# A change to a kernel

A Trainium2 kernel in Tile for eight cores. Each change is traced through the code before it is run; then its result is given, and at the end why.

## The inputs

From the reference program:

~~~python
kernel_name = 'mk_cond_seq_d1_seqx_r2_d9c5c8'
~~~

The reference program's inputs, by name, type and shape, before any split over the cores:

~~~text
x: bfloat16 [2, 2048, 512]
cond_1024: bfloat16 [2, 512]
L0_cond_Wc: bfloat16 [512, 3072]
L0_cond_bc: bfloat16 [3072]
L0_cond_Wq: bfloat16 [512, 512]
L0_cond_bq: bfloat16 [512]
L0_cond_Wk: bfloat16 [512, 512]
L0_cond_bk: bfloat16 [512]
L0_cond_Wv: bfloat16 [512, 512]
L0_cond_bv: bfloat16 [512]
L0_cond_Wo: bfloat16 [512, 512]
L0_cond_bo: bfloat16 [512]
L0_cond_W1: bfloat16 [512, 2048]
L0_cond_b1: bfloat16 [2048]
L0_cond_W2: bfloat16 [2048, 512]
L0_cond_b2: bfloat16 [512]
~~~

## The kernel

This version passes the check below.

~~~python
import contextlib
from concourse import bass, mybir
from concourse.libnrt import (
    TRN2_NUM_CORES_PER_NODE,
    PhysicalAddress,
    get_dma_mask_from_physical,
    logical_to_physical_core_id,
)
from concourse.kernels.custom_comms.operand import DstId, remote_transfer
BF = mybir.dt.bfloat16
F32 = mybir.dt.float32
ALU = mybir.AluOpType
AF = mybir.ActivationFunctionType
ET = mybir.EngineType
NODE = TRN2_NUM_CORES_PER_NODE
GROUPS = [list(range(8))]
S = 2048
H = 512
EPS = 1e-5
QB = 512
NQB = S // QB
NCH = 4
PSUM = bass.MemoryType.PSUM
def input_shard_spec():
    return {}
def _phys(arm, rank):
    node_id_4 = arm.node_id_4
    lg = arm.logical % NODE
    return logical_to_physical_core_id(lg - lg % 8 + rank, node_id_4 & 1, trn_type="TRN2")
def _pick(ps, pd, taken, n):
    free = get_dma_mask_from_physical(ps, pd) & ~taken
    mine = [e for e in range(16) if free >> e & 1][:n]
    assert len(mine) == n, (ps, pd, hex(free))
    return sum(1 << e for e in mine)
def kernel(tc, ins, outs):
    nc = tc.nc
    out = outs[0]
    ins = {k: v[(slice(None),) * len(v.shape)] for k, v in ins.items()}
    x = ins["x"].rearrange("b s f -> (b s) f")
    Wc, bc = ins["L0_cond_Wc"], ins["L0_cond_bc"]
    cond = ins["cond_1024"]
    Wq, Wk, Wv, Wo = (ins["L0_cond_W" + n] for n in "qkvo")
    bq, bk, bv, bo = (ins["L0_cond_b" + n] for n in "qkvo")
    W1, b1, W2, b2 = (ins["L0_cond_" + n] for n in ("W1", "b1", "W2", "b2"))
    pid = nc.sync.partition_id()
    bat = nc.sync.snap(pid // 4)
    grp = nc.sync.snap(pid % 4)
    es = contextlib.ExitStack()
    with es:
        es.enter_context(tc.manual_schedule(engines={ET.PE, ET.Activation, ET.SP}))
        cst = es.enter_context(tc.tile_pool(name="cst", bufs=1))
        sm = es.enter_context(tc.tile_pool(name="sm", bufs=6))
        pp = es.enter_context(tc.tile_pool(name="pp", bufs=6))
        yp = es.enter_context(tc.tile_pool(name="yp", bufs=2))
        ps_s = es.enter_context(tc.tile_pool(name="ps_s", bufs=3, space=PSUM))
        ps_a = es.enter_context(tc.tile_pool(name="ps_a", bufs=1, space=PSUM))
        ps_m = es.enter_context(tc.tile_pool(name="ps_m", bufs=1, space=PSUM))
        early = contextlib.ExitStack()
        def T(shape, dt, name):
            return cst.tile(shape, dt, name=name)
        def mm(o, l, r, a, z, **kw):
            nc.tensor.matmul(o, l, r, start=a, stop=z, **kw)
        def bank(shape, dt):
            return ps_m.tile(shape, dt, name="ps")
        kT = [T([128, 512], BF, f"kT{c}") for c in range(NCH)]
        kS = [T([128, 512], BF, f"kS{c}") for c in range(NCH)]
        qT = [T([128, 512], BF, f"qT{c}") for c in range(NCH)]
        qS = [T([128, 512], BF, f"qS{c}") for c in range(NCH)]
        va = [T([128, 4, 4, 33], BF, f"va{c}") for c in range(NCH)]
        xnT = [T([128, 4, 512], BF, f"xnT{c}") for c in range(NCH)]
        wcg = T([128, 4, 4 * H], BF, "wcg")
        wo = T([128, 4, H], BF, "wo")
        w1 = T([128, 4, 2048], BF, "w1")
        w2 = T([128, 16, H], BF, "w2")
        b1T = T([128, 16], BF, "b1T")
        bcT = T([128, 24], BF, "bcT")
        bcast = T([128, 4, H], BF, "bcast")
        xo = T([128, NQB, H], BF, "xo")
        gath = T([128, NQB, 8, H], BF, "gath")
        yall = T([128, NQB, 4, 128], BF, "yall")
        bqkv = T([128, 3], BF, "bqkv")
        wmk = T([128, 4, 192], BF, "wmk")
        wmq = T([128, 4, 192], BF, "wmq")
        wmv = T([128, 4, 128], BF, "wmv")
        cT = T([128, 4], BF, "cT")
        xs = early.enter_context(tc.tile_pool(name="xs", bufs=10))
        ea = early.enter_context(tc.tile_pool(name="ea", bufs=1))
        xw = early.enter_context(tc.tile_pool(name="xw", bufs=4))
        wca = ea.tile([128, 4, 1024], BF, name="wca")
        wqkv = [ea.tile([128, 4, 128], BF, name=f"w{n}") for n in "qkv"]
        Wcv = Wc.rearrange("(k p) n -> p k n", p=128)
        bcv = bc.rearrange("(j p) -> p j", p=128)
        nc.scalar.dma_start(out=wca[:], in_=Wcv[:, :, 0:1024])
        nc.sync.dma_start(out=cT[:], in_=cond[bass.ds(bat, 1), :].rearrange("o (k p) -> p (o k)", p=128))
        xt = {}
        def load_x(t):
            xt[t] = xs.tile([128, H], BF, name="xx")
            nc.sync.dma_start(out=xt[t][:], in_=x[bass.ds(bat * S + t * 128, 128), :])
        def load_w(i, W):
            nc.sync.dma_start(out=wqkv[i][:], in_=W.rearrange("(k p) n -> p k n", p=128)[:, :, bass.ds(grp * 128, 128)])
        for t in range(4):
            load_x(t)
        nc.scalar.dma_start(out=bcT[:, 0:8], in_=bcv[:, 0:8])
        load_w(1, Wk)
        load_w(0, Wq)
        load_w(2, Wv)
        for i, bb in ((1, bk), (0, bq), (2, bv)):
            nc.sync.dma_start(out=bqkv[:, i:i + 1], in_=bb[bass.ds(grp * 128, 128)].unsqueeze(1))
        ident = T([128, 128], BF, "ident")
        nc.gpsimd.memset(ident[:], 0.0)
        nc.gpsimd.affine_select(out=ident[:], in_=ident[:], compare_op=ALU.not_equal, fill=1.0,
                                base=0, pattern=[[-1, 128]], channel_multiplier=1)
        mhalf = T([128, 4], F32, "mhalf")
        nc.gpsimd.memset(mhalf[:], -0.5)
        for c in range(NCH):
            nc.gpsimd.memset(va[c][:, :, :, 32:33], 1.0)
        warm = T([128, 512], BF, "warm")
        nc.vector.memset(warm[:], 0.0)
        def warmup(n):
            ps = bank([128, 512], F32)
            for _ in range(n):
                mm(ps[:], warm[:, 0:128], warm[:], True, True)
        ec = T([128, 4], F32, "ec")
        nc.scalar.activation(ec[:], cT[:], AF.Exp, scale=-1.0)
        nc.vector.tensor_scalar_add(ec[:], ec[:], 1.0)
        rc = T([128, 4], F32, "rc")
        nc.vector.reciprocal(rc[:], ec[:])
        sT = T([128, 4], BF, "sT")
        nc.vector.tensor_mul(sT[:], rc[:], cT[:])
        c6T = T([128, 24], F32, "c6T")
        def cond_cols(j0, j1, w, wo_):
            ps = bank([128, 512], F32)
            for j in range(j0, j1):
                for k in range(4):
                    mm(ps[:, j - j0:j - j0 + 1], w[:, k, j * 128 - wo_:(j + 1) * 128 - wo_], sT[:, k:k + 1], k == 0, k == 3)
            nc.vector.tensor_add(c6T[:, j0:j1], ps[:, 0:j1 - j0], bcT[:, j0:j1])
        def stats(src, mv):
            st = sm.tile([128, 6], F32, name="st")
            nc.vector.bn_stats(st[:], src)
            nc.vector.bn_aggr(mv, st[:])
        def rstd(mv, rs, n):
            ve = sm.tile([128, 4], F32, name="ve")
            nc.vector.tensor_scalar_add(ve[:, 0:n], mv, EPS)
            nc.gpsimd.tensor_tensor(rs, ve[:, 0:n], mhalf[:, 0:n], op=ALU.pow)
        xnt = {}
        def ln1(t0, n, eng):
            mv = sm.tile([128, 4, 2], F32, name="mv")
            rs = sm.tile([128, 4], F32, name="rs")
            for i in range(n):
                stats(xt[t0 + i][:], mv[:, i])
            rstd(mv[:, 0:n, 1], rs[:, 0:n], n)
            for i in range(n):
                xnt[t0 + i] = xw.tile([128, H], BF, name="xn")
                eng.tensor_scalar(xnt[t0 + i][:], xt[t0 + i][:], mv[:, i, 0:1], rs[:, i:i + 1],
                                  op0=ALU.subtract, op1=ALU.mult)
        def transposes(pt, t0):
            for i in range(2):
                for k in range(4):
                    nc.tensor.transpose(pt[:, k, i * 128:(i + 1) * 128], xnt[t0 + i][:, k * 128:(k + 1) * 128], ident[:])
        warmup(24)
        ln1(0, 2, nc.vector)
        cond_cols(0, 8, wca, 0)
        sc1 = T([128, 4], F32, "sc1")
        nc.vector.tensor_scalar_add(sc1[:], c6T[:, 4:8], 1.0)
        shb = T([128, 4], BF, "shb")
        nc.vector.tensor_copy(shb[:], c6T[:, 0:4])
        ln1(2, 2, nc.vector)
        pt0 = ps_s.tile([128, 2, 4, 256], BF, name="sp")
        transposes(pt0[:, 0], 0)
        nc.scalar.activation(xnT[0][:, :, 0:256], pt0[:, 0], AF.Copy)
        psb = bank([128, 512], F32)
        for i in (1, 0, 2):
            for k in range(4):
                mm(psb[:, i:i + 1], wqkv[i][:, k], shb[:, k:k + 1], k == 0, k == 3)
        cqkv = T([128, 3], F32, "cqkv")
        for k in range(4):
            nc.vector.tensor_scalar_mul(wmk[:, k, 0:128], wqkv[1][:, k], sc1[:, k:k + 1])
        for k in range(4):
            nc.gpsimd.tensor_scalar_mul(wmq[:, k, 0:128], wqkv[0][:, k], sc1[:, k:k + 1])
        transposes(pt0[:, 1], 2)
        nc.vector.tensor_copy(xnT[0][:, :, 256:512], pt0[:, 1])
        nc.vector.tensor_add(cqkv[:], psb[:, 0:3], bqkv[:])
        nc.vector.tensor_copy(wmk[:, :, 128:192], wmk[:, :, 0:64])
        nc.gpsimd.tensor_copy(wmq[:, :, 128:192], wmq[:, :, 0:64])
        for k in range(4):
            nc.gpsimd.tensor_scalar_mul(wmv[:, k], wqkv[2][:, k], sc1[:, k:k + 1])
        for t in range(4, 8):
            load_x(t)
        ln1(4, 2, nc.gpsimd)
        def proj(ps, w, o, c):
            for k in range(4):
                mm(ps, w[:, k, o:o + 128], xnT[c][:, k], k == 0, k == 3)
        pkq = ps_s.tile([128, 2, 512], F32, name="sp")
        proj(pkq[:, 0], wmk, 0, 0)
        proj(pkq[:, 1], wmq, 0, 0)
        nc.vector.tensor_scalar_add(kT[0][:], pkq[:, 0], cqkv[:, 1:2])
        nc.scalar.activation(qT[0][:], pkq[:, 1], AF.Identity, bias=cqkv[:, 0:1])
        def v_proj(c):
            ps = bank([128, 4, 128], F32)
            for t in range(4):
                for k in range(4):
                    mm(ps[:, t], xnT[c][:, k, t * 128:(t + 1) * 128], wmv[:, k], k == 0, k == 3)
            nc.vector.tensor_copy(va[c][:, :, :, 0:32], ps[:].rearrange("p t (h d) -> p t h d", h=4))
        def chunk_T(c, h):
            pt = bank([128, 4, 256], BF)
            transposes(pt, c * 4 + 2 * h)
            nc.vector.tensor_copy(xnT[c][:, :, h * 256:(h + 1) * 256], pt[:])
        def dup(dst, src):
            nc.sync.dma_start(out=dst[64:128, :], in_=src[0:64, :])
            nc.sync.dma_start(out=dst[0:64, :], in_=src[64:128, :])
        def chunk_K(c):
            ps = bank([128, 512], F32)
            proj(ps[:], wmk, 0, c)
            nc.vector.tensor_scalar_add(kT[c][:], ps[:], cqkv[:, 1:2])
            dup(kS[c], kT[c])
        def chunk_Q(c):
            ps = bank([128, 512], F32)
            proj(ps[:], wmq, 0, c)
            nc.vector.tensor_scalar_add(qT[c][:], ps[:], cqkv[:, 0:1])
            dup(qS[c], qT[c])
        seq = [(0, pr, 4 * c + 2 * d, c == 0 and d == 0, d == 1, c) for c in range(4) for pr in range(2) for d in range(2)]
        seq += [(q, pr, 2 * d, d == 0, d == 7, None) for q in range(1, NQB) for pr in range(2) for d in range(8)]
        seq = [(q, pr, kt, kt == 0 or (c is not None and kt % 4 == 0), last, c) for q, pr, kt, _, last, c in seq]
        NIT = len(seq)
        slots = {}
        ptl = {}
        accs = {}
        accS = [T([128, 4, 2, 33], F32, f"accS{p}") for p in range(2)]
        ys = {}
        def qk(j):
            q, pr, kt, _, _, _ = seq[j]
            a = ps_s.tile([128, 2, 512], F32, name="sp")
            b = yield_slot = None
            slots[j] = [a, None]
            return a
        def qk_mm(tile_, q, pr, kt, odd, plain):
            own = (pr == 0) != odd or plain
            if plain:
                base = pr * 64
            else:
                base = 64 if odd else 0
            k_, q_ = (kT, qT) if own else (kS, qS)
            for h in range(2):
                r = base + h * 32
                mm(tile_[:, h], k_[kt // 4][r:r + 32, (kt % 4) * 128:(kt % 4 + 1) * 128], q_[q][r:r + 32, :], True, True,
                   tile_position=(r, 0))
        def emit_qk(j):
            q, pr, kt, _, _, _ = seq[j]
            plain = j == 0
            a = ps_s.tile([128, 2, 512], F32, name="sp")
            b = ps_s.tile([128, 2, 512], F32, name="sp")
            qk_mm(a, q, pr, kt, False, plain)
            qk_mm(b, q, pr, kt + 1, True, plain)
            slots[j] = [a, b]
        def emit_exp(j, i):
            p = pp.tile([128, 2, 512], BF, name="p")
            nc.scalar.activation(p[:], slots[j][i][:], AF.Exp, scale=1.0 / 32.0)
            ptl[j, i] = p
        def emit_pv(j):
            q, pr, kt0, first, last, c = seq[j]
            if first:
                accs[0] = ps_a.tile([128, 4, 2, 33], F32, name="acc")
            acc = accs[0]
            for i in range(2):
                kt = kt0 + i
                p = ptl.pop((j, i))
                for h in range(2):
                    for s in range(4):
                        mm(acc[:, s, h], p[:, h, s * 128:(s + 1) * 128], va[kt // 4][:, kt % 4, pr * 2 + h],
                           first and i == 0 and h == 0 and s == 0, last and i == 1, skip_group_check=True)
            if not last:
                return
            if q not in ys:
                ys[q] = yp.tile([128, 4, 4, 32], BF, name="y")
            y = ys[q]
            src = acc
            if c is not None:
                if c == 0:
                    nc.vector.tensor_copy(accS[pr][:], acc[:])
                else:
                    nc.vector.tensor_add(accS[pr][:], acc[:], accS[pr][:])
                if c < 3:
                    return
                src = accS[pr]
            rl = sm.tile([128, 4, 2, 1], F32, name="rl")
            nc.vector.reciprocal(rl[:], src[:, :, :, 32:33])
            nc.vector.tensor_mul(y[:, :, pr * 2:pr * 2 + 2], src[:, :, :, 0:32], rl[:].broadcast_to([128, 4, 2, 32]))
        st = {}
        def y_T(q):
            pt = bank([128, 4, 128], BF)
            for s in range(4):
                nc.tensor.transpose(pt[:, s], ys[q][:, s].rearrange("p h d -> p (h d)"), ident[:])
            yT = yp.tile([128, 4, 128], BF, name="yT")
            nc.vector.tensor_scalar_add(yT[:], pt[:], cqkv[:, 2:3])
            exchange(q, yT)
        def exchange(q, yT):
            tcc = st["cc"]
            arr = tcc.sems[q]
            for arm in tc.SwitchCoreId([ET.Pool], n=4 * NODE):
                rank = arm.logical % 8
                me = arm.pa.phys
                taken = 0
                trs = []
                for s in range(4):
                    pd = _phys(arm, rank // 4 * 4 + s)
                    m = _pick(me, pd, taken, 4)
                    taken |= m
                    pa = PhysicalAddress.from_phys(pd)
                    trs.append(remote_transfer(dst_ids=[DstId(rid=arm.pa.rid, pnc=pa.pnc)], dma_engine_mask=m,
                                               remote_sem=arr.sem, src=yT[:, s], dst=yall[:, q, rank % 4]))
                tcc.remote_dma_fused(trs)
            tcc.wait_inc(arr, 16, acquire=[yall[:, q]])
        def gather(q, ot):
            tcc = st["cc"]
            arr = tcc.sems[4 + q]
            for arm in tc.SwitchCoreId([ET.Pool], n=4 * NODE):
                rank = arm.logical % 8
                pd = _phys(arm, 0)
                m = _pick(arm.pa.phys, pd, 0, 8)
                pa = PhysicalAddress.from_phys(pd)
                tcc.remote_dma_fused([remote_transfer(dst_ids=[DstId(rid=arm.pa.rid, pnc=pa.pnc)], dma_engine_mask=m,
                                                      remote_sem=arr.sem, src=ot[:], dst=gath[:, q, rank])])
                if rank == 0:
                    tcc.wait_inc(arr, 64, acquire=[gath[:, q]])
            for b in range(2):
                nc.sync.dma_start(out=out[b, q * QB:(q + 1) * QB, :].rearrange("(s p) f -> p s f", p=128),
                                  in_=gath[:, q, b * 4:b * 4 + 4])
        def mlp(q):
            d = {}
            wk = st["wk"]
            def wo_mm():
                ps = bank([128, 512], F32)
                for g in range(4):
                    mm(ps[:], yall[:, q, g], wo[:, g], g == 0, g == 3)
                x1 = d["x1"] = wk.tile([128, H], F32, name="x1")
                nc.vector.tensor_add(x1[:], ps[:], xo[:, q])
                mv = sm.tile([128, 4, 2], F32, name="mv")
                rs = sm.tile([128, 4], F32, name="rs")
                stats(x1[:], mv[:, 0])
                rstd(mv[:, 0:1, 1], rs[:, 0:1], 1)
                xn = d["xn"] = wk.tile([128, H], BF, name="xn2")
                nc.vector.tensor_scalar(xn[:], x1[:], mv[:, 0, 0:1], rs[:, 0:1], op0=ALU.subtract, op1=ALU.mult)
                nc.vector.tensor_add(x1[:], x1[:], gbias[:, 1])
            def tr():
                xn = d["xn"]
                pt = bank([128, 4, 128], BF)
                for k in range(4):
                    nc.tensor.transpose(pt[:, k], xn[:, k * 128:(k + 1) * 128], ident[:])
                xm = d["xm"] = wk.tile([128, 4, 128], BF, name="xm")
                for k in range(4):
                    nc.vector.tensor_scalar(xm[:, k], pt[:, k], st["sc2"][:, k:k + 1], c6T[:, 12 + k:13 + k],
                                            op0=ALU.mult, op1=ALU.add)
                d["hb"] = wk.tile([128, 16, 128], F32, name="hb")
            def w1_mm(m4):
                ph = bank([128, 4, 128], F32)
                for mmi in range(4):
                    m = m4 * 4 + mmi
                    for k in range(4):
                        mm(ph[:, mmi], w1[:, k, m * 128:(m + 1) * 128], d["xm"][:, k], k == 0, k == 3)
                nc.vector.tensor_tensor(d["hb"][:, m4 * 4:m4 * 4 + 4], ph[:],
                                        b1T[:, m4 * 4:m4 * 4 + 4].unsqueeze(2).broadcast_to([128, 4, 128]), op=ALU.add)
            def gelu(a, z):
                if "hT" not in d:
                    d["hT"] = wk.tile([128, 16, 128], BF, name="hT")
                nc.scalar.activation(d["hT"][:, a:z], d["hb"][:, a:z], AF.Gelu)
            def w2_mm(i, n):
                if i == 0:
                    d["po"] = bank([128, 512], F32)
                for m in range(16 * i // n, 16 * (i + 1) // n):
                    mm(d["po"][:], d["hT"][:, m], w2[:, m], m == 0, m == 15)
                if i == n - 1:
                    ot = wk.tile([128, H], BF, name="ot")
                    nc.vector.tensor_add(ot[:], d["po"][:], d["x1"][:])
                    gather(q, ot)
            return wo_mm, tr, w1_mm, gelu, w2_mm
        wl = {}
        def load_gates(i):
            if i == 0:
                for a in range(2):
                    nc.sync.dma_start(out=wcg[:, :, a * 1024:(a + 1) * 1024], in_=Wcv[:, :, 1024 + a * 1024:2048 + a * 1024])
                nc.sync.dma_start(out=bcT[:, 8:24], in_=bcv[:, 8:24])
                for i_, src in enumerate((bc[1024:1536], bc[2560:3072], bo, b2)):
                    nc.sync.dma_start(out=bcast[:, i_], in_=src.unsqueeze(0).broadcast_to([128, H]))
            else:
                nc.sync.dma_start(out=wo[:], in_=Wo.rearrange("(k p) n -> p k n", p=128))
                for a in range(2):
                    nc.sync.dma_start(out=w1[:, :, a * 1024:(a + 1) * 1024],
                                      in_=W1.rearrange("(k p) n -> p k n", p=128)[:, :, a * 1024:(a + 1) * 1024])
                for a in range(2):
                    nc.sync.dma_start(out=w2[:, a * 8:a * 8 + 8],
                                      in_=W2.rearrange("(k p) n -> p k n", p=128)[:, a * 8:a * 8 + 8])
                nc.sync.dma_start(out=b1T[:], in_=b1.rearrange("(j p) -> p j", p=128))
                for q in range(NQB):
                    nc.sync.dma_start(out=xo[:, q], in_=x[bass.ds(bat * S + q * QB + grp * 128, 128), :])
        gb = T([128, 2, H], BF, "gb")
        gbias = T([128, 2, H], BF, "gbias")
        sTb = T([128, 4, 128], BF, "sTb")
        nc.gpsimd.tensor_copy(sTb[:], sT[:].unsqueeze(2).broadcast_to([128, 4, 128]))
        def cond2():
            cond_cols(12, 20, wcg, 1024)
            sc2 = st["sc2"] = T([128, 4], F32, "sc2")
            nc.vector.tensor_scalar_add(sc2[:], c6T[:, 16:20], 1.0)
        def gate(i):
            c0 = (0, 1536)[i]
            ps = bank([128, 512], F32)
            for k in range(4):
                mm(ps[:], sTb[:, k], wcg[:, k, c0:c0 + H], k == 0, k == 3)
            nc.vector.tensor_add(gb[:, i], ps[:], bcast[:, i])
            nc.vector.tensor_mul(gbias[:, i], gb[:, i], bcast[:, 2 + i])
            if i == 0:
                for k in range(4):
                    nc.vector.tensor_mul(wo[:, k], wo[:, k], gb[:, 0])
                for q in range(NQB):
                    nc.vector.tensor_add(xo[:, q], xo[:, q], gbias[:, 0])
            else:
                for k in range(16):
                    nc.gpsimd.tensor_mul(w2[:, k], w2[:, k], gb[:, 1])
        forced = {}
        def at(it, fn, *a):
            forced.setdefault(it, []).append((fn, a))
        for c in range(1, NCH):
            b0 = 4 * (c - 1)
            at(b0, chunk_K, c)
            at(b0 + 1, v_proj, c)
            if c < 3:
                at(b0 + 2, chunk_T, c + 1, 0)
                at(b0 + 3, chunk_T, c + 1, 1)
        pend = []
        def bg(start, gap, cost, fn, *a):
            pend.append((start, gap, cost, fn, a))
        bg(8, 1, 0.6, cond2)
        bg(10, 1, 1.05, chunk_Q, 1)
        bg(11, 1, 1.05, gate, 0)
        bg(12, 1, 1.05, gate, 1)
        bg(13, 1, 1.05, chunk_Q, 2)
        bg(14, 1, 1.05, chunk_Q, 3)
        bg(17, 1, 0.3, y_T, 0)
        def open_late():
            early.close()
            st["wk"] = es.enter_context(tc.tile_pool(name="wk", bufs=2))
            st["cc"] = es.enter_context(tc.collective(replica_groups=GROUPS, shared_outs=[yall[:], gath[:]], sems=2 * NQB))
        ms = {}
        def add_mlp(q, start):
            def first():
                ms[q] = mlp(q)
                ms[q][0]()
            bg(start, 1, 1.05, first)
            bg(0, 3, 0.3, lambda: ms[q][1]())
            for m4 in range(4):
                bg(0, 2 if m4 == 0 else 1, 1.05, lambda m4=m4: ms[q][2](m4))
            if m4 == 3:
                bg(0, 1, 0.0, lambda: ms[q][3](0, 16))
                for i in range(4):
                    bg(0, 2 if i == 0 else 1, 1.05, lambda i=i: ms[q][4](i, 4))
        add_mlp(0, 21)
        bg(33, 1, 0.3, y_T, 1)
        add_mlp(1, 37)
        bg(49, 1, 0.3, y_T, 2)
        add_mlp(2, 53)
        emit_qk(0)
        psw = ps_s.tile([128, 2, 512], F32, name="sp")
        proj(psw[:, 0], wmk, 64, 0)
        proj(psw[:, 1], wmq, 64, 0)
        swb = T([128, 2], F32, "swb")
        nc.sync.dma_start(out=swb[64:128, :], in_=cqkv[0:64, 0:2])
        nc.sync.dma_start(out=swb[0:64, :], in_=cqkv[64:128, 0:2])
        nc.vector.tensor_scalar_add(kS[0][:], psw[:, 0], swb[:, 1:2])
        nc.vector.tensor_scalar_add(qS[0][:], psw[:, 1], swb[:, 0:1])
        v_proj(0)
        for t in range(8, 16):
            load_x(t)
        ln1(6, 2, nc.gpsimd)
        chunk_T(1, 0)
        chunk_T(1, 1)
        def ln_at(c, h):
            ln1(c * 4 + 2 * h, 2, nc.gpsimd)
        at(0, ln_at, 2, 0)
        at(1, ln_at, 2, 1)
        at(4, ln_at, 3, 0)
        at(5, ln_at, 3, 1)
        def zero_gath(i):
            nc.gpsimd.memset(gath[:, i // 8, i % 8], 0.0)
        last_it = -10
        spent = 0.0
        for j in range(NIT + 1):
            if j < NIT:
                emit_exp(j, 0)
            if j + 1 < NIT:
                emit_qk(j + 1)
            if j < NIT:
                emit_exp(j, 1)
            if j >= 1:
                emit_pv(j - 1)
            for fn, a in forced.get(j, ()):
                fn(*a)
            if j == 4:
                load_gates(0)
            if j == 9:
                load_gates(1)
            if j == 10:
                for i in range(32):
                    zero_gath(i)
            if j == 12:
                open_late()
            spent = max(spent - 0.85, -0.9)
            while pend and j >= pend[0][0] and j - last_it >= pend[0][1] and spent < 0.3:
                _, _, cost, fn, a = pend.pop(0)
                fn(*a)
                last_it = j
                spent += cost
        for _, _, _, fn, a in pend:
            fn(*a)
        y_T(3)
        wo_mm, tr, w1_mm, gelu, w2_mm = mlp(3)
        wo_mm()
        tr()
        for m4 in range(4):
            w1_mm(m4)
            gelu(m4 * 4, m4 * 4 + 4)
        w2_mm(0, 1)
~~~

## The check

Each version is built for the chip and then run in the instruction-level simulator with its race detector on. The run must end, and the outputs must be finite and agree with the reference within bounds. A version can fail by a data race, a semaphore race, a deadlock, NaN or inf, wrong values, a read of memory that it has not written, or a refusal by the build. The simulator fills memory that was never written with NaN and refuses most reads of bytes that still belong to an earlier tile. Tile gives a tile its slot at its first write; tiles of one tag take their slots in the order in which the code first writes them, while other ready work may be reordered; a deadlock over slots is found when the kernel is built. The race detector takes semaphore waits and drains, with what follows from them, as order. Queue order serves between TensorE's matmuls and transposes, except in the row-tile case below; on another engine it does not order a compute instruction's write after an earlier compute instruction's read, whatever the distance. It also counts as data races, when nothing orders them, two engines on one PSUM bank and 32-partition quadrant, reads included; two matmuls from different row tiles of one tiling mode into one bank and quadrant; and two Pool instructions in which different Q7 cores both read or both write the same 16 partitions, the cores being counted from each operand's start partition. A wait on an engine's compute instruction covers its earlier compute instructions. Most reads of SBUF or PSUM bytes last written under another tensor's name are refused, padding included.

## Change 1, to the kernel above

~~~diff
--- before.py
+++ after.py
@@ -90,43 +90,39 @@
         wqkv = [ea.tile([128, 4, 128], BF, name=f"w{n}") for n in "qkv"]
         Wcv = Wc.rearrange("(k p) n -> p k n", p=128)
         bcv = bc.rearrange("(j p) -> p j", p=128)
-        nc.scalar.dma_start(out=wca[:], in_=Wcv[:, :, 0:1024])
-        nc.sync.dma_start(out=cT[:], in_=cond[bass.ds(bat, 1), :].rearrange("o (k p) -> p (o k)", p=128))
+        nc.scalar.dma_start(out=wca[:, :, 0:512], in_=Wcv[:, :, 0:512])
+        apid = nc.scalar.partition_id()
+        agrp = nc.scalar.snap(apid % 4)
         xt = {}
         def load_x(t):
             xt[t] = xs.tile([128, H], BF, name="xx")
             nc.sync.dma_start(out=xt[t][:], in_=x[bass.ds(bat * S + t * 128, 128), :])
         def load_w(i, W):
-            nc.sync.dma_start(out=wqkv[i][:], in_=W.rearrange("(k p) n -> p k n", p=128)[:, :, bass.ds(grp * 128, 128)])
-        for t in range(4):
+            nc.scalar.dma_start(out=wqkv[i][:], in_=W.rearrange("(k p) n -> p k n", p=128)[:, :, bass.ds(agrp * 128, 128)])
+        load_x(0)
+        nc.sync.dma_start(out=cT[:], in_=cond[bass.ds(bat, 1), :].rearrange("o (k p) -> p (o k)", p=128))
+        for t in range(1, 4):
             load_x(t)
+        nc.scalar.dma_start(out=wca[:, :, 512:1024], in_=Wcv[:, :, 512:1024])
         nc.scalar.dma_start(out=bcT[:, 0:8], in_=bcv[:, 0:8])
         load_w(1, Wk)
         load_w(0, Wq)
         load_w(2, Wv)
         for i, bb in ((1, bk), (0, bq), (2, bv)):
             nc.sync.dma_start(out=bqkv[:, i:i + 1], in_=bb[bass.ds(grp * 128, 128)].unsqueeze(1))
+        for t in range(4, 10):
+            load_x(t)
         ident = T([128, 128], BF, "ident")
         nc.gpsimd.memset(ident[:], 0.0)
         nc.gpsimd.affine_select(out=ident[:], in_=ident[:], compare_op=ALU.not_equal, fill=1.0,
                                 base=0, pattern=[[-1, 128]], channel_multiplier=1)
-        mhalf = T([128, 4], F32, "mhalf")
-        nc.gpsimd.memset(mhalf[:], -0.5)
         for c in range(NCH):
             nc.gpsimd.memset(va[c][:, :, :, 32:33], 1.0)
         warm = T([128, 512], BF, "warm")
-        nc.vector.memset(warm[:], 0.0)
         def warmup(n):
             ps = bank([128, 512], F32)
             for _ in range(n):
                 mm(ps[:], warm[:, 0:128], warm[:], True, True)
-        ec = T([128, 4], F32, "ec")
-        nc.scalar.activation(ec[:], cT[:], AF.Exp, scale=-1.0)
-        nc.vector.tensor_scalar_add(ec[:], ec[:], 1.0)
-        rc = T([128, 4], F32, "rc")
-        nc.vector.reciprocal(rc[:], ec[:])
-        sT = T([128, 4], BF, "sT")
-        nc.vector.tensor_mul(sT[:], rc[:], cT[:])
         c6T = T([128, 24], F32, "c6T")
         def cond_cols(j0, j1, w, wo_):
             ps = bank([128, 512], F32)
@@ -139,9 +135,7 @@
             nc.vector.bn_stats(st[:], src)
             nc.vector.bn_aggr(mv, st[:])
         def rstd(mv, rs, n):
-            ve = sm.tile([128, 4], F32, name="ve")
-            nc.vector.tensor_scalar_add(ve[:, 0:n], mv, EPS)
-            nc.gpsimd.tensor_tensor(rs, ve[:, 0:n], mhalf[:, 0:n], op=ALU.pow)
+            nc.gpsimd.tensor_scalar(rs, mv, EPS, -0.5, op0=ALU.add, op1=ALU.pow)
         xnt = {}
         def ln1(t0, n, eng):
             mv = sm.tile([128, 4, 2], F32, name="mv")
@@ -157,44 +151,68 @@
             for i in range(2):
                 for k in range(4):
                     nc.tensor.transpose(pt[:, k, i * 128:(i + 1) * 128], xnt[t0 + i][:, k * 128:(k + 1) * 128], ident[:])
-        warmup(24)
-        ln1(0, 2, nc.vector)
+        es_dve = contextlib.ExitStack()
+        es_dve.enter_context(tc.manual_schedule(engines={ET.PE, ET.Activation, ET.SP, ET.DVE}))
+        nc.vector.memset(warm[:], 0.0)
+        warmup(16)
+        mv0 = sm.tile([128, 4, 2], F32, name="mv")
+        rs0 = sm.tile([128, 4], F32, name="rs")
+        stats(xt[0][:], mv0[:, 0])
+        ec = T([128, 4], F32, "ec")
+        nc.scalar.activation(ec[:], cT[:], AF.Exp, scale=-1.0)
+        nc.vector.tensor_scalar_add(ec[:], ec[:], 1.0)
+        rc = T([128, 4], F32, "rc")
+        nc.vector.reciprocal(rc[:], ec[:])
+        sT = T([128, 4], BF, "sT")
+        nc.vector.tensor_mul(sT[:], rc[:], cT[:])
+        stats(xt[1][:], mv0[:, 1])
+        rstd(mv0[:, 0:2, 1], rs0[:, 0:2], 2)
+        def norm(t, mv, rs, i, eng=None):
+            xnt[t] = xw.tile([128, H], BF, name="xn")
+            nc.vector.tensor_scalar(xnt[t][:], xt[t][:], mv[:, i, 0:1], rs[:, i:i + 1], op0=ALU.subtract, op1=ALU.mult)
+        norm(0, mv0, rs0, 0)
+        norm(1, mv0, rs0, 1)
+        pt0 = ps_s.tile([128, 2, 4, 256], BF, name="sp")
+        transposes(pt0[:, 0], 0)
+        nc.scalar.activation(xnT[0][:, :, 0:256], pt0[:, 0], AF.Copy)
+        stats(xt[2][:], mv0[:, 2])
+        stats(xt[3][:], mv0[:, 3])
+        rstd(mv0[:, 2:4, 1], rs0[:, 2:4], 2)
+        norm(2, mv0, rs0, 2)
+        norm(3, mv0, rs0, 3)
         cond_cols(0, 8, wca, 0)
         sc1 = T([128, 4], F32, "sc1")
         nc.vector.tensor_scalar_add(sc1[:], c6T[:, 4:8], 1.0)
         shb = T([128, 4], BF, "shb")
         nc.vector.tensor_copy(shb[:], c6T[:, 0:4])
-        ln1(2, 2, nc.vector)
-        pt0 = ps_s.tile([128, 2, 4, 256], BF, name="sp")
-        transposes(pt0[:, 0], 0)
-        nc.scalar.activation(xnT[0][:, :, 0:256], pt0[:, 0], AF.Copy)
+        transposes(pt0[:, 1], 2)
+        warmup(3)
         psb = bank([128, 512], F32)
         for i in (1, 0, 2):
             for k in range(4):
                 mm(psb[:, i:i + 1], wqkv[i][:, k], shb[:, k:k + 1], k == 0, k == 3)
         cqkv = T([128, 3], F32, "cqkv")
         for k in range(4):
+            nc.scalar.activation(wmq[:, k, 0:128], wqkv[0][:, k], AF.Copy, scale=sc1[:, k:k + 1])
+        for k in range(4):
             nc.vector.tensor_scalar_mul(wmk[:, k, 0:128], wqkv[1][:, k], sc1[:, k:k + 1])
-        for k in range(4):
-            nc.gpsimd.tensor_scalar_mul(wmq[:, k, 0:128], wqkv[0][:, k], sc1[:, k:k + 1])
-        transposes(pt0[:, 1], 2)
         nc.vector.tensor_copy(xnT[0][:, :, 256:512], pt0[:, 1])
         nc.vector.tensor_add(cqkv[:], psb[:, 0:3], bqkv[:])
-        nc.vector.tensor_copy(wmk[:, :, 128:192], wmk[:, :, 0:64])
-        nc.gpsimd.tensor_copy(wmq[:, :, 128:192], wmq[:, :, 0:64])
         for k in range(4):
             nc.gpsimd.tensor_scalar_mul(wmv[:, k], wqkv[2][:, k], sc1[:, k:k + 1])
-        for t in range(4, 8):
-            load_x(t)
-        ln1(4, 2, nc.gpsimd)
         def proj(ps, w, o, c):
             for k in range(4):
                 mm(ps, w[:, k, o:o + 128], xnT[c][:, k], k == 0, k == 3)
+        warmup(3)
         pkq = ps_s.tile([128, 2, 512], F32, name="sp")
         proj(pkq[:, 0], wmk, 0, 0)
         proj(pkq[:, 1], wmq, 0, 0)
         nc.vector.tensor_scalar_add(kT[0][:], pkq[:, 0], cqkv[:, 1:2])
         nc.scalar.activation(qT[0][:], pkq[:, 1], AF.Identity, bias=cqkv[:, 0:1])
+        nc.gpsimd.tensor_copy(wmq[:, :, 128:192], wmq[:, :, 0:64])
+        nc.vector.tensor_copy(wmk[:, :, 128:192], wmk[:, :, 0:64])
+        es_dve.close()
+        ln1(4, 2, nc.vector)
         def v_proj(c):
             ps = bank([128, 4, 128], F32)
             for t in range(4):
@@ -320,8 +338,16 @@
                 pa = PhysicalAddress.from_phys(pd)
                 tcc.remote_dma_fused([remote_transfer(dst_ids=[DstId(rid=arm.pa.rid, pnc=pa.pnc)], dma_engine_mask=m,
                                                       remote_sem=arr.sem, src=ot[:], dst=gath[:, q, rank])])
-                if rank == 0:
+                if rank == 0 and q == NQB - 1:
                     tcc.wait_inc(arr, 64, acquire=[gath[:, q]])
+            if q == NQB - 1:
+                store(q)
+        def gather_wait(q):
+            for arm in tc.SwitchCoreId([ET.Pool], n=4 * NODE):
+                if arm.logical % 8 == 0:
+                    st["cc"].wait_inc(st["cc"].sems[4 + q], 64, acquire=[gath[:, q]])
+            store(q)
+        def store(q):
             for b in range(2):
                 nc.sync.dma_start(out=out[b, q * QB:(q + 1) * QB, :].rearrange("(s p) f -> p s f", p=128),
                                   in_=gath[:, q, b * 4:b * 4 + 4])
@@ -351,8 +377,8 @@
                     nc.vector.tensor_scalar(xm[:, k], pt[:, k], st["sc2"][:, k:k + 1], c6T[:, 12 + k:13 + k],
                                             op0=ALU.mult, op1=ALU.add)
                 d["hb"] = wk.tile([128, 16, 128], F32, name="hb")
-            def w1_mm(m4):
-                ph = bank([128, 4, 128], F32)
+            def w1_mm(m4, ph=None):
+                ph = bank([128, 4, 128], F32) if ph is None else ph.rearrange("p (m t) -> p m t", m=4)
                 for mmi in range(4):
                     m = m4 * 4 + mmi
                     for k in range(4):
@@ -456,7 +482,9 @@
         bg(33, 1, 0.3, y_T, 1)
         add_mlp(1, 37)
         bg(49, 1, 0.3, y_T, 2)
+        bg(0, 1, 0, gather_wait, 0)
         add_mlp(2, 53)
+        at(60, gather_wait, 1)
         emit_qk(0)
         psw = ps_s.tile([128, 2, 512], F32, name="sp")
         proj(psw[:, 0], wmk, 64, 0)
@@ -467,13 +495,13 @@
         nc.vector.tensor_scalar_add(kS[0][:], psw[:, 0], swb[:, 1:2])
         nc.vector.tensor_scalar_add(qS[0][:], psw[:, 1], swb[:, 0:1])
         v_proj(0)
-        for t in range(8, 16):
+        for t in range(10, 16):
             load_x(t)
-        ln1(6, 2, nc.gpsimd)
+        ln1(6, 2, nc.vector)
         chunk_T(1, 0)
         chunk_T(1, 1)
         def ln_at(c, h):
-            ln1(c * 4 + 2 * h, 2, nc.gpsimd)
+            ln1(c * 4 + 2 * h, 2, nc.vector)
         at(0, ln_at, 2, 0)
         at(1, ln_at, 2, 1)
         at(4, ln_at, 3, 0)
@@ -508,13 +536,18 @@
                 fn(*a)
                 last_it = j
                 spent += cost
+        y_T(3)
         for _, _, _, fn, a in pend:
             fn(*a)
-        y_T(3)
+        warmup(6)
         wo_mm, tr, w1_mm, gelu, w2_mm = mlp(3)
         wo_mm()
+        gather_wait(2)
+        warmup(10)
         tr()
+        warmup(2)
         for m4 in range(4):
-            w1_mm(m4)
+            w1_mm(m4, ps_s.tile([128, 2, 512], F32, name="sp")[:, 0])
+        for m4 in range(4):
             gelu(m4 * 4, m4 * 4 + 4)
         w2_mm(0, 1)
~~~

### Trace

1. Hunks in order.
 - Loads: `wca` in two halves; `load_w` on the ACT queue with `agrp`; `cT` after `load_x(0)`; loads 4 to 9 moved up (tag "xx", 10 slots).
 - `mhalf` and `ve` go; `rstd` becomes one Pool `tensor_scalar`; the `warm` memset and the SiLU chain move.
 - The opening is rewritten under `es_dve`, which adds DVE to the manual engines; `wmq` scaling goes to ACT; three warmups are placed there.
 - `gather` waits only for q=3; `gather_wait` and `store` are new (semaphores 4+q, `gath`).
 - `w1_mm` takes an optional `ph`; `gather_wait(0)` is in `pend`, `gather_wait(1)` at 60.
 - LN moves from Pool to DVE; loads 10 to 15 remain late.
 - Tail: `y_T(3)` before `pend`, warmups, `gather_wait(2)`, four "sp" tiles for W1.

2. Loads. `load_x` 0 to 9 fill ten fresh slots, so SP waits for none. Loads 10 to 15 take the slots of xt0 to xt5. Readers of xt0 to xt3 are `stats` and `norm`; of xt4 and xt5, `ln1(4, 2, nc.vector)`. All stand before `for t in range(10, 16)`. `agrp` is snapped on the scalar engine and used only in DMAs issued there, with offsets 0, 128, 256 or 384 plus 128, at most 512. Both halves of `wca` together cover columns 0 to 1023, which `cond_cols(0, 8, wca, 0)` reads.

3. Names. `mhalf` was read only in `rstd`, whose new body no longer uses it. `warm` is written by `nc.vector.memset(warm[:], 0.0)` just before `warmup(16)`. `sT` is written before `cond_cols` and before `sTb`. `norm` is defined before its calls, and `store` is a closure that exists by the first loop trip.

4. Operands. `rstd` gives (var + EPS)^-0.5 in fp32, source step 2 elements, both operands in SBUF, so Pool touches no PSUM. The ACT scaling uses `scale=sc1[:, k:k + 1]`, an fp32 [128,1] pointer; the Trainium skill's ScalarE page lists scale as an immediate or per-partition pointer, and ACTIVATE computes func(scale*in+bias). Result: the same `wmq` as the Pool multiply gave.

5. Can DVE, now in program order, form a cycle in the opening? DVE: memset, stats 0, `ec` add (needs ACT Exp), `sT`, stats 1, norms 0 and 1 (need Pool `rstd`), stats and norms 2 and 3, `c6T` add, `sc1`, `shb`, four `wmk`, xnT copy, `cqkv`, `kT[0]`, `wmk` copy. PE: warmup, transposes 0 and 1, cond_cols, transposes 2 and 3, warmup(3), `psb`, warmup(3), proj. Of DVE's results PE's cond_cols reads only `sT`; of PE's results the `c6T` add reads only cond_cols. Transposes 2 and 3 need norms earlier on DVE. ACT: Exp, first xnT copy, `wmq` after `sc1`, `qT[0]`. Every edge points to an earlier entry; Pool's `rstd` needs only stats.

6. Tag "ps", one slot: warmup, cond_cols, warmup, `psb`, warmup. The last warmup needs `psb` released, that is `nc.vector.tensor_add(cqkv[:], psb[:, 0:3], bqkv[:])`. What precedes that on DVE is `wmk` and the copy of `pt0[:, 1]`, whose transposes PE has issued before. No PE work behind the warmup is awaited, so no cycle over the slot.

7. PSUM banks. `pt0` is 2*4*256*2 = 4096 bytes: half 0 in one bank, half 1 in the next. ACT reads half 0 while PE may write half 1 in another bank. `pkq` is likewise one bank per half: DVE reads half 0, ACT half 1. No two engines share a bank unordered.

8. `wmq[:, :, 128:192]` and the `wmk` copy now come after the first proj, which reads columns 0 to 127. Their first reader is `proj(psw[:, 0], wmk, 64, 0)` and its twin, columns 64 to 191, later in the code. The copies read columns 0 to 63 that ACT or DVE wrote; Tile tracks the cross-engine dependency. Write precedes read.

9. Tag "xn", 4 slots, on DVE. 4 and 5 replace 0 and 1 (transposed); 6 and 7 replace 2 and 3; 8 and 9 at trip 0 replace 4 and 5, transposed in `chunk_T(1, 0)`; 12 and 13 at trip 4 replace 8 and 9, transposed at trip 2; 14 and 15 at trip 5 replace 10 and 11, transposed at trip 3. No slot is needed before its reader is issued.

10. Does `at(60, gather_wait, 1)` come after `gather(1)`? NIT = 16+48 = 64. Running `spent`: cond2 at 8, chunk_Q(1) at 10, gates at 11 and 12, chunk_Q at 13 and 14, y_T(0) at 17. mlp(0): first 21, tr 24, W1 26 to 29, gelu 30, W2 32 to 35. y_T(1) runs at 36 with spent -0.1 before it. mlp(1): first 37, tr 40, W1 42 to 45, gelu 46, W2 48 to 51, so `gather(1)` is emitted at 51. y_T(2) 52, `gather_wait(0)` 53. mlp(2): first 54, tr 57, W1 59 to 62, gelu 63. The loop ends at 64, leaving four W2 pieces. Hence waits 0 and 1 follow their sends by 18 and 9 trips.

11. Tail. `y_T(3)` takes "ps" before `w2_mm(0, 4)` opens `po`; nothing else asks for the slot between the four pieces. `gather(2)` is emitted in the last piece, and `gather_wait(2)` after `wo_mm()`. Across cores: gather(2) of any core follows its exchange(3), and rank 0's exchange(3) send precedes its own `gather_wait(2)`. So no ring in the written order.

12. Could Tile place a `gather_wait` on Pool ahead of its own send, Pool not being manual? Then rank 0 would wait for 64 with its own increments missing. The printed lines do not show how `SwitchCoreId` and `wait_inc` are ordered against each other; each q has its own semaphore `sems[4 + q]`, and written order is right. This stays a residue, as does an arm left empty for ranks other than 0.

13. Is `gath` read too soon? `store(q)` follows `wait_inc(..., acquire=[gath[:, q]])` for all four q; for q=3 in `gather` itself. Other ranks read the zeros of `zero_gath`, written at trip 10.

14. Tail W1: four "sp" tiles over three slots. The fourth waits for the first `hb` add on DVE, which needs only its own matmuls. `[:, 0]` is [128,512] fp32, one bank, viewed as 4 by 128. In the written order the Gelu slices stand after all four adds.

15. Weighing: values are algebraically unchanged, slots close, and the waits come after their sends. Riskiest is the split gather; `acquire=[gath[:, q]]` before `store(q)` closes the read, while Pool placement is the remaining doubt, with nested `manual_schedule` a smaller one. A pass is expected.

Verdict before the run: it passes the check (chance of passing: 77 in 100).

### Result

The version was refused by the build.

~~~text
AssertionError: tensor_scalar on nc.gpsimd: op0=add and op1=pow must each be one of bypass, add, subtract, mult, max, min, is_equal, is_gt, is_ge, is_le, is_lt, the Pool engine's TENSOR_SCALAR op set (neuron-cc: NCC_IXCG966 "Instruction engine check failed (Pool)"; a bit-vector op pair is a Vector-engine-only form there, NCC_IBIR766). not_equal and the bit-vector ops run on nc.vector.tensor_scalar; divide, pow, mod and abs_max on neither engine's tensor_scalar
~~~

## Trying a fix

The message refuses a `tensor_scalar` on `nc.gpsimd` with `op0=add` and `op1=pow`: the Pool engine's TENSOR_SCALAR set holds `add` but not `pow`, and it adds that `pow` runs on neither engine's `tensor_scalar`. The line is the new body of `rstd`, `nc.gpsimd.tensor_scalar(rs, mv, EPS, -0.5, op0=ALU.add, op1=ALU.pow)`; step 4 checked its value and memory, not its op set. The kernel before the change took the power with `nc.gpsimd.tensor_tensor` against `mhalf`, and that built. A repair can bring back this form with its -0.5 operand. Moving the fused call to DVE would not do. The `add` is legal on Pool and stays there, so DVE's new manual order gains no instruction. `rstd` is the only printed place with `pow`, and it serves both `ln1` and `mlp`.

~~~diff
--- before.py
+++ after.py
@@ -119,4 +119,6 @@
         for c in range(NCH):
             nc.gpsimd.memset(va[c][:, :, :, 32:33], 1.0)
+        mhalf = T([128, 4], F32, "mhalf")
+        nc.gpsimd.memset(mhalf[:], -0.5)
         warm = T([128, 512], BF, "warm")
         def warmup(n):
@@ -136,5 +138,7 @@
             nc.vector.bn_aggr(mv, st[:])
         def rstd(mv, rs, n):
-            nc.gpsimd.tensor_scalar(rs, mv, EPS, -0.5, op0=ALU.add, op1=ALU.pow)
+            ve = sm.tile([128, 4], F32, name="ve")
+            nc.gpsimd.tensor_scalar_add(ve[:, 0:n], mv, EPS)
+            nc.gpsimd.tensor_tensor(rs, ve[:, 0:n], mhalf[:, 0:n], op=ALU.pow)
         xnt = {}
         def ln1(t0, n, eng):
~~~

The power returns to the form that built before, and the add is in the permitted set. `mhalf` and the six small `ve` slots take the same space as in the passing kernel. Both Pool instructions start at partition 0, so each Q7 core keeps its own partitions. What weighs against a pass is what the refusal may have hidden: the nested `manual_schedule`, the separate `gather_wait` arms and the ACT scaling with a pointer scale. Chance of passing: 79 in 100.

The patched version passed the check.

The run confirms that the refused form was the only fault the check found; the patched version was not run on a chip. The patch cures the fault: the power is again a Pool `tensor_tensor`. It gives up the single fused instruction and the removal of `mhalf` and `ve`, and keeps the add on Pool. No printed line shows another place to mend.

## Why change 1 failed

Each op of a `tensor_scalar` must belong to that instruction's set on its engine, and acceptance in `tensor_tensor` does not extend to it. The rule comes from the message. Before the change, `rstd` kept within it by two separate instructions: a vector-engine add of EPS, then a Pool `tensor_tensor` that read its exponent from a constant tile. The first call met in the changed code is `rstd(mv0[:, 0:2, 1], rs0[:, 0:2], 2)`.

On a chip. The build refuses this version, so no program exists and nothing reaches a chip.

The trace in hindsight. Step 4 went wrong by omission. It wrote "in fp32, source step 2 elements, both operands in SBUF, so Pool touches no PSUM", and took it without a word that the power carries over from `tensor_tensor`. The code before the change showed it only there, with a constant tile kept for the exponent. That the change made a new pair of ops was visible, though the allowed set is only in the message.

Step 12 is also false in its premise. It has rank 0 waiting on Pool for 64, but `wait_inc` here, without `block_collective=True`, executes nothing and holds no engine; later accesses of `gath[:, q]` wait, here the reads in `store`. Step 13's conclusion stands on that. Step 15 then ranked the split gather as the main risk, with nested `manual_schedule` behind it, and left `rstd` out. The patched version kept both and passed.

To carry over. When a change writes a new `tensor_scalar`, gives one other ops or moves it to another engine, check each of `op0` and `op1` against that instruction's own op set on the engine it names; pow being accepted in `tensor_tensor` does not carry over.
